# A change to a kernel

A Trainium2 kernel in Tile. Each change is traced through the code before it is run; then its result is given, and at the end why.

## The inputs

From the reference program:

~~~python
kernel_name = 'mk_adaln_d1_jaxref_r8_f4a0f6'
~~~

The reference program's inputs, by name, type and shape:

~~~text
L0_attn_x: float32 [2, 1024, 256]
L0_attn_Wq: float32 [256, 2048]
L0_attn_bq: float32 [2048]
L0_attn_Wk: float32 [256, 2048]
L0_attn_bk: float32 [2048]
L0_attn_Wv: float32 [256, 2048]
L0_attn_bv: float32 [2048]
L0_attn_Wo: float32 [2048, 256]
L0_attn_bo: float32 [256]
L0_ffn_wq_gate: int32 [704, 256]
L0_ffn_s_gate: float32 [704]
L0_ffn_wq_up: int32 [704, 256]
L0_ffn_s_up: float32 [704]
L0_ffn_wq_down: int32 [256, 704]
L0_ffn_s_down: float32 [256]
L0_c: float32 [2, 256]
L0_wmod: float32 [256, 1536]
~~~

## The kernel

This version passes the check below.

~~~python
from contextlib import ExitStack
import numpy as np
import concourse.bass as bass
import concourse.tile as tile
from concourse import mybir
from concourse.bass import ts
from concourse.masks import make_identity
from concourse._compat import with_exitstack
F32 = mybir.dt.float32
I32 = mybir.dt.int32
AF = mybir.ActivationFunctionType
ALU = mybir.AluOpType
PSUM = bass.MemoryType.PSUM
P = 128
B, S, D = 2, 1024, 256
H, DH = 16, 128
HID = 704
NT = S // P
KC = D // P
HG = 2
NG = H // HG
NF = (HID + P - 1) // P
QB = 512
NB = S // QB
EPS = 1e-5
ZERO_POINT = 128.0
SCALE = DH ** -0.5
MASKED = -1e37
FLT_MAX = float(np.finfo(np.float32).max)
@with_exitstack
def adaln_block(ctx: ExitStack, tc: tile.TileContext, a, cos_d, sin_d, out):
    nc = tc.nc
    pool = lambda name, bufs, **k: ctx.enter_context(tc.tile_pool(name=name, bufs=bufs, **k))
    const = pool("const", 1)
    small = pool("small", 6)
    xnp = pool("xn", 4)
    fpool = pool("f", 2)
    ps_a = pool("ps_a", 2, space=PSUM)
    ps_o = pool("ps_o", 1, space=PSUM)
    ps_y = pool("ps_y", 1, space=PSUM)
    ps_sc = pool("ps_sc", 2, space=PSUM)
    x = [const.tile([P, NT, D], F32, name=f"x{b}") for b in range(B)]
    x_d = a["L0_attn_x"]
    rows = xnp.tile([P, D], F32, tag="xn", name="rows")[:48, :P]
    rows_s = const.tile([2 + 2 * NF, P], F32, name="rows_s")
    row_c = xnp.tile([P, D], F32, tag="xn", name="row_c")[: B * KC, :P]
    R_BQ, R_BK, R_BV = 0, 16, 32
    R_SD, R_SG, R_SU = 0, 2, 2 + NF
    full = (HID // P) * P
    wmod = fpool.tile([P, KC, 6 * D], F32, tag="f", name="wmod")
    def load_wmod(eng, c0, c1):
        for k in range(KC):
            eng.dma_start(wmod[:, k, c0:c1], a["L0_wmod"][k * P : (k + 1) * P, c0:c1])
    nc.scalar.dma_start(row_c, a["L0_c"].rearrange("b (k p) -> (b k) p", p=P))
    load_wmod(nc.scalar, 0, 2 * D)
    for t in range(NT):
        nc.sync.dma_start(x[0][:, t, :], x_d[0, ts(t, P), :])
    ident = const.tile([P, P], F32, name="ident")
    make_identity(nc, ident)
    ones = const.tile([P, P], F32, name="ones")
    nc.gpsimd.memset(ones, 1.0)
    warm = const.tile([P, 1], F32, name="warm")
    nc.scalar.activation(warm, ones[:, :1], AF.Silu)
    for r, name in ((R_BQ, "L0_attn_bq"), (R_BK, "L0_attn_bk"), (R_BV, "L0_attn_bv")):
        nc.scalar.dma_start(rows[r : r + H, :], a[name].rearrange("(h p) -> h p", p=P))
    eps_t = const.tile([P, 1], F32, name="eps_t")
    nc.gpsimd.memset(eps_t, EPS)
    mask = const.tile([P, NT, P], F32, name="mask")
    nc.gpsimd.memset(mask, 0.0)
    nc.gpsimd.affine_select(
        out=mask[:, NT - 1, :],
        in_=mask[:, NT - 1, :],
        compare_op=ALU.is_ge,
        fill=MASKED,
        base=0,
        pattern=[[-1, P]],
        channel_multiplier=1,
    )
    nc.gpsimd.memset(rows_s, 0.0)
    cols = const.tile([P, 48], F32, name="cols")
    cols_s = const.tile([P, 2 + 2 * NF], F32, name="cols_s")
    modT = const.tile([P, 4, KC, B], F32, name="modT")
    gate = {
        (n, b): const.tile([P, D], F32, name=f"g{n}{b}") for n in ("a", "b") for b in range(B)
    }
    bo_bc = const.tile([P, D], F32, name="bo_bc")
    bvacc = const.tile([P, D], F32, name="bvacc")
    sc = const.tile([P, B, KC], F32, name="sc")
    def modulation(which):
        pm = ps_a.tile([P, 512], F32, tag="a", name=f"pm{which}")
        for n in range(2):
            m = 3 * (which // 2) + n
            for f in range(KC):
                at = (n * KC + f) * B
                for k in range(KC):
                    nc.tensor.matmul(
                        pm[:, at : at + B],
                        wmod[:, k, m * D + f * P : m * D + (f + 1) * P],
                        sc[:, :, k],
                        start=(k == 0),
                        stop=(k == KC - 1),
                    )
        pms[which] = pm
    pms = {}
    def shift_scale(which):
        nc.vector.tensor_copy(
            modT[:, which : which + 2].rearrange("p n f b -> p (n f b)"),
            pms[which][:, : 2 * KC * B],
        )
        nc.vector.tensor_scalar(modT[:, which + 1], modT[:, which + 1], 1.0, None, ALU.add)
    sc_bcs = []
    def gates(n, b):
        if not sc_bcs:
            t = fpool.tile([P, B, KC, P], F32, tag="f", name="sc_bc")
            for b_ in range(B):
                for k in range(KC):
                    nc.gpsimd.tensor_scalar(t[:, b_, k, :], ones, sc[:, b_, k : k + 1], None, ALU.mult)
            sc_bcs.append(t)
        m = {"a": 2, "b": 5}[n]
        pg = ps_a.tile([P, 512], F32, tag="a", name=f"pg_{n}{b}")
        for k in range(KC):
            nc.tensor.matmul(
                pg[:, :D],
                sc_bcs[0][:, b, k, :],
                wmod[:, k, m * D : (m + 1) * D],
                start=(k == 0),
                stop=(k == KC - 1),
            )
        sgn = xnp.tile([P, D], F32, tag="xn", name=f"sgn_{n}{b}")
        nc.vector.tensor_scalar(sgn, pg[:, :D], 0.0, 2.0, ALU.is_ge, ALU.mult)
        mag = xnp.tile([P, D], F32, tag="xn", name=f"mag_{n}{b}")
        nc.vector.tensor_scalar(mag, pg[:, :D], -1.0, None, ALU.mult)
        nc.vector.scalar_tensor_tensor(mag, pg[:, :D], 0.25, mag, ALU.max, ALU.max)
        nc.vector.scalar_tensor_tensor(gate[n, b], sgn, -1.0, mag, ALU.add, ALU.mult)
    def turn_rows(src, name):
        n = src.shape[0]
        pt = ps_a.tile([P, 512], F32, tag="a", name=f"pt_{name}")
        nc.tensor.transpose(pt[:, :n], src, ident[:n, :n])
        return pt[:, :n]
    hpool = pool("hT", 1)
    wpool = pool("w", 2)
    vpool = pool("v", 2)
    qkpool = pool("qk", 2)
    rot = pool("rot", 2)
    ppool = pool("p", 3)
    ptpool = pool("pT", 1)
    opool = pool("attnT", 2)
    cos_t = hpool.tile([P, S], F32, tag="cs0", name="cos_t")
    sin_t = hpool.tile([P, S], F32, tag="cs1", name="sin_t")
    stats = {}
    def ln_stats(b, name, t):
        if t == 0:
            stats[b, name] = (
                small.tile([P, NT, 2], F32, tag="mv", name=f"mv_{name}{b}", bufs=2),
                small.tile([P, NT], F32, tag="rstd", name=f"rstd_{name}{b}", bufs=2),
            )
        st = small.tile([P, 6], F32, tag="st", name=f"st_{name}{b}_{t}")
        nc.vector.bn_stats(st, x[b][:, t, :])
        nc.vector.bn_aggr(stats[b, name][0][:, t, :], st)
    def ln_sqrt(b, name, t0, t1):
        mv, rstd = stats[b, name]
        nc.scalar.activation(rstd[:, t0:t1], mv[:, t0:t1, 1], AF.Sqrt, bias=eps_t)
    xns = {}
    def ln_scale(b, name, blk):
        mv, rstd = stats[b, name]
        sl = ts(blk, 4)
        nc.vector.reciprocal(rstd[:, sl], rstd[:, sl])
        for t in range(4 * blk, 4 * blk + 4):
            xn = xnp.tile([P, D], F32, tag="xn", name=f"xn_{name}{b}_{t}")
            nc.vector.tensor_scalar(
                xn, x[b][:, t, :], mv[:, t, 0:1], rstd[:, t : t + 1], ALU.subtract, ALU.mult
            )
            xns[b, name, t] = xn
    def ln_turn(b, name, blk, which, dest):
        for f in range(KC):
            pt = ps_a.tile([P, 512], F32, tag="a", name=f"ptx_{name}{b}_{blk}_{f}")
            for j in range(4):
                nc.tensor.transpose(
                    pt[:, ts(j, P)], xns[b, name, 4 * blk + j][:, ts(f, P)], ident
                )
            nc.vector.tensor_scalar(
                dest[:, f, :],
                pt,
                modT[:, which + 1, f, b : b + 1],
                modT[:, which, f, b : b + 1],
                ALU.mult,
                ALU.add,
            )
    wT = {n: const.tile([P, KC, HID], F32, name=f"w{n}T") for n in ("gate", "up")}
    wdT = [const.tile([P, NF, D], F32, name=f"wdT{b}") for b in range(B)]
    deqs = {}
    def ffn_weight_load(n, r_s):
        raw = fpool.tile([P, NF, D], I32, tag="f", name=f"raw_{n}")
        src = a[f"L0_ffn_wq_{n}"]
        nc.scalar.dma_start(raw[:, : NF - 1, :], src[:full].rearrange("(c p) d -> p c d", p=P))
        nc.scalar.dma_start(raw[: HID - full, NF - 1, :], src[full:])
        deq = fpool.tile([P, NF, D], F32, tag="f", name=f"deq_{n}")
        for c in range(NF):
            m = min(P, HID - c * P)
            nc.gpsimd.tensor_scalar(
                deq[:m, c, :],
                raw[:m, c, :],
                -ZERO_POINT,
                cols_s[:m, r_s + c : r_s + c + 1],
                ALU.add,
                ALU.mult,
            )
        deqs[n] = deq
    def ffn_weight_turn(n, k):
        for c0, c1 in ((0, 4), (4, NF)):
            pt = ps_a.tile([P, 512], F32, tag="a", name=f"ptw_{n}{k}{c0}")
            for c in range(c0, c1):
                m = min(P, HID - c * P)
                nc.tensor.transpose(
                    pt[:, (c - c0) * P : (c - c0) * P + m], deqs[n][:m, c, ts(k, P)], ident[:m, :m]
                )
            w = min(c1 * P, HID) - c0 * P
            nc.scalar.copy(wT[n][:, k, c0 * P : c0 * P + w], pt[:, :w])
    def ffn_down_load():
        raw = fpool.tile([P, KC, HID], I32, tag="f", name="raw_down")
        nc.scalar.dma_start(raw, a["L0_ffn_wq_down"].rearrange("(k p) h -> p k h", p=P))
        deq = fpool.tile([P, KC, NF * P], F32, tag="f", name="deq_down")
        nc.gpsimd.memset(deq[:, :, HID:], 0.0)
        for k in range(KC):
            nc.gpsimd.tensor_scalar(
                deq[:, k, :HID],
                raw[:, k, :],
                -ZERO_POINT,
                cols_s[:, R_SD + k : R_SD + k + 1],
                ALU.add,
                ALU.mult,
            )
        deqs["down"] = deq
    def ffn_down_turn(c0):
        pt = ps_a.tile([P, 512], F32, tag="a", name=f"ptw_down{c0}")
        for c in range(c0, c0 + 2):
            for k in range(KC):
                nc.tensor.transpose(
                    pt[:, (c - c0) * D + k * P : (c - c0) * D + (k + 1) * P],
                    deqs["down"][:, k, ts(c, P)],
                    ident,
                )
        for b in range(B):
            nc.vector.tensor_tensor(
                wdT[b][:, c0 : c0 + 2, :],
                pt.rearrange("p (c d) -> p c d", c=2),
                gate["b", b].unsqueeze(1).to_broadcast([P, 2, D]),
                ALU.mult,
            )
    hT = {}
    def load_proj(b, g):
        w = {}
        for n in ("q", "k", "v"):
            t = wpool.tile([P, KC, HG * DH], F32, tag=f"w{n}", name=f"w{n}_{b}{g}")
            nc.sync.dma_start(
                t, a[f"L0_attn_W{n}"][:, ts(g, HG * DH)].rearrange("(k p) n -> p k n", p=P)
            )
            w[n] = t
        weights[b, g] = w
    def load_out(b, g):
        t = wpool.tile([P, HG, D], F32, tag="wo", name=f"wo_{b}{g}")
        nc.sync.dma_start(
            t, a["L0_attn_Wo"][ts(g, HG * DH), :].rearrange("(h p) d -> p h d", p=P)
        )
        if b == 0:
            for h in range(HG):
                c = R_BV + g * HG + h
                bw = small.tile([P, D], F32, tag="bw", name=f"bw_{g}{h}", bufs=2)
                nc.gpsimd.tensor_scalar(bw, t[:, h, :], cols[:, c : c + 1], None, ALU.mult)
                nc.gpsimd.tensor_tensor(bvacc, bvacc, bw, ALU.add)
        for h in range(HG):
            nc.gpsimd.tensor_tensor(t[:, h, :], t[:, h, :], gate["a", b], ALU.mult)
        weights[b, g]["o"] = t
    gbo = {}
    def bias_row():
        pb = ps_y.tile([P, 512], F32, tag="y", name="pbias")
        nc.tensor.matmul(pb[:, :D], ones, bvacc, start=True, stop=True)
        nc.vector.tensor_tensor(bo_bc, pb[:, :D], bo_bc, ALU.add)
        for b in range(B):
            gbo[b] = const.tile([P, D], F32, name=f"gbo{b}")
            nc.gpsimd.tensor_tensor(gbo[b], gate["a", b], bo_bc, ALU.mult)
    def add_bias(b, t):
        nc.gpsimd.tensor_tensor(x[b][:, t, :], x[b][:, t, :], gbo[b], ALU.add)
    vs, qks, outs, dens, rdens, probs, pTs = {}, {}, {}, {}, {}, {}, {}
    weights = {}
    def project_v(b, g, t):
        if t == 0:
            vs[b, g] = vpool.tile([P, NT, HG * DH], F32, tag="v", name=f"v_{b}{g}")
        pv = ps_a.tile([P, 512], F32, tag="a", name=f"pv_{b}{g}{t}")
        for j in range(2):
            n, r = divmod(t + j, QB // P)
            for k in range(KC):
                nc.tensor.matmul(
                    pv[:, ts(j, HG * DH)],
                    hT[b, n][:, k, ts(r, P)],
                    weights[b, g]["v"][:, k, :],
                    start=(k == 0),
                    stop=(k == KC - 1),
                )
        nc.scalar.copy(vs[b, g][:, t : t + 2, :].rearrange("p t d -> p (t d)"), pv)
    def project_qk(u, s, n):
        b, g, h = u
        head = g * HG + h
        if n == 0:
            qks[u, s] = qkpool.tile([P, S], F32, tag=f"{s}T", name=f"{s}T_{b}{g}{h}")
        dst = qks[u, s]
        pq = ps_a.tile([P, 512], F32, tag="a", name=f"p{s}_{b}{g}{h}{n}")
        for k in range(KC):
            nc.tensor.matmul(
                pq,
                weights[b, g][s][:, k, ts(h, DH)],
                hT[b, n][:, k, :],
                start=(k == 0),
                stop=(k == KC - 1),
            )
        c = (R_BQ if s == "q" else R_BK) + head
        sl, half = ts(n, QB), DH // 2
        r1 = rot.tile([P, QB], F32, tag="r1", name=f"r1_{s}{b}{g}{h}{n}")
        for to, of in ((slice(0, half), slice(half, DH)), (slice(half, DH), slice(0, half))):
            nc.scalar.activation(r1[to], pq[of], AF.Identity, bias=cols[of, c : c + 1])
        nc.vector.scalar_tensor_tensor(
            dst[:, sl], pq, cols[:, c : c + 1], cos_t[:, sl], ALU.add, ALU.mult
        )
        nc.gpsimd.tensor_tensor(r1, r1, sin_t[:, sl], ALU.mult)
        nc.gpsimd.tensor_tensor(dst[:, sl], dst[:, sl], r1, ALU.add)
    def score(u, i):
        b, g, h = u
        tag = f"{b}{g}{h}{i}"
        qT, kT = qks[u, "q"], qks[u, "k"]
        L = (i + 1) * P
        if i == 0:
            dens[u] = small.tile([P, NT], F32, tag="den", name=f"den_{tag}", bufs=3)
            rdens[u] = small.tile([P, NT], F32, tag="rden", name=f"rden_{tag}", bufs=3)
        ps = ps_sc.tile([P, S], F32, tag="sc", name=f"ps_{tag}")
        for c in range(0, L, 512):
            e = min(L, c + 512)
            nc.tensor.matmul(ps[:, c:e], qT[:, ts(i, P)], kT[:, c:e], start=True, stop=True)
        nmax = small.tile([P, 1], F32, tag="nmax", name=f"nmax_{tag}")
        nc.vector.tensor_tensor_reduce(
            ps[:, :L],
            ps[:, :L],
            mask[:, NT - 1 - i :, :].rearrange("p t k -> p (t k)"),
            -SCALE,
            FLT_MAX,
            ALU.add,
            ALU.min,
            nmax,
        )
        return ps, nmax
    def expo(u, i, ps, nmax):
        b, g, h = u
        tag = f"{b}{g}{h}{i}"
        L = (i + 1) * P
        p = ppool.tile([P, S], F32, tag="p", name=f"p_{tag}")
        nc.scalar.activation(
            p[:, :L], ps[:, :L], AF.Exp, bias=nmax, scale=-1.0, accum_out=dens[u][:, i : i + 1]
        )
        probs[u, i] = p
    t32 = [const.tile([P, 4, 4, 4 * (j + 1), 32], F32, name=f"t32_{j}") for j in range(NB)]
    def turned(u, i):
        b, g, h = u
        blk, j = divmod(i, 4)
        p = probs.pop((u, i))
        nc.vector.transpose(
            t32[blk][:, :, j, : i + 1, :].rearrange("p c k b -> p k c b"),
            p[:, : (i + 1) * P].rearrange("p (k c a) -> p k c a", c=4, a=32),
        )
        if j < 3:
            return
        pT = ptpool.tile(
            [P, 4, 4, 4 * (blk + 1), 32], F32, tag=f"pT{blk}", name=f"pT_{b}{g}{h}{blk}"
        )
        pTs[u, blk] = pT
        for c in range(4):
            for r in range(4):
                nc.sync.dma_start(pT[ts(c, 32), r], t32[blk][ts(r, 32), c])
    pos = {}
    def values(u, blk, k0, k1):
        b, g, h = u
        if blk == 0 and k0 == 0:
            outs[u] = opool.tile([P, S], F32, tag="o", name=f"o_{b}{g}{h}")
        if k0 == 0:
            pos[u, blk] = ps_o.tile([P, 512], F32, tag="o", name=f"po_{b}{g}{h}{blk}")
        po = pos[u, blk]
        last = 4 * blk + 3
        pT = pTs[u, blk].rearrange("p r i k b -> p i r k b")
        for k in range(k0, k1):
            off = max(0, k - 4 * blk)
            nc.tensor.matmul(
                po[:, off * P :],
                vs[b, g][:, k, ts(h, DH)],
                pT[:, off:, :, k, :],
                start=(k == 0),
                stop=(k == last),
            )
        if k1 == last + 1:
            nc.scalar.copy(outs[u][:, ts(blk, QB)], po)
    def project_out(u, t):
        b, g, h = u
        if t % 4 == 0:
            nc.vector.reciprocal(rdens[u][:, t : t + 4], dens[u][:, t : t + 4])
        py = ps_y.tile([P, 512], F32, tag="y", name=f"py_{b}{g}{h}{t}")
        nc.tensor.matmul(
            py[:, :D], outs[u][:, ts(t, P)], weights[b, g]["o"][:, h, :], start=True, stop=True
        )
        nc.vector.scalar_tensor_tensor(
            x[b][:, t, :], py[:, :D], rdens[u][:, t : t + 1], x[b][:, t, :], ALU.mult, ALU.add
        )
    h2s, gTs = {}, {}
    def new_h2(b, blk):
        tag = (f"hT{blk}", f"cs{blk}")[b]
        h2s[b, blk] = hpool.tile([P, KC, QB], F32, tag=tag, name=f"h2_{b}{blk}")
        return h2s[b, blk]
    def hidden(b, blk, c):
        if c == 0:
            gTs[b, blk] = fpool.tile([P, NF, QB], F32, tag="f", name=f"gT_{b}{blk}")
        m = min(P, HID - c * P)
        pg = ps_sc.tile([P, S], F32, tag="sc", name=f"pgu_{b}{blk}{c}")
        for j, n in enumerate(("gate", "up")):
            for k in range(KC):
                nc.tensor.matmul(
                    pg[:m, ts(j, QB)],
                    wT[n][:, k, c * P : c * P + m],
                    h2s[b, blk][:, k, :],
                    start=(k == 0),
                    stop=(k == KC - 1),
                )
        sg = ppool.tile([P, QB], F32, tag="p", name=f"sg_{b}{blk}{c}")
        nc.scalar.activation(sg[:m], pg[:m, :QB], AF.Silu)
        nc.vector.tensor_tensor(gTs[b, blk][:m, c, :], sg[:m], pg[:m, QB:], ALU.mult)
    def down(b, blk, j):
        t = blk * 4 + j
        pd = ps_y.tile([P, 512], F32, tag="y", name=f"pd_{b}{t}")
        for c in range(NF):
            m = min(P, HID - c * P)
            nc.tensor.matmul(
                pd[:, :D],
                gTs[b, blk][:m, c, ts(j, P)],
                wdT[b][:m, c, :],
                start=(c == 0),
                stop=(c == NF - 1),
            )
        yo = rot.tile([P, D], F32, tag="r1", name=f"yo_{b}{t}")
        nc.vector.tensor_tensor(yo, pd[:, :D], x[b][:, t, :], ALU.add)
        nc.sync.dma_start(out[b, ts(t, P), :], yo)
    units = [(b, g, h) for b in range(B) for g in range(NG) for h in range(HG)]
    N = len(units)
    def extras(n, i):
        if n == 0 and i in (4, 6):
            gates("a", i // 2 - 2)
            if i == 4:
                load_out(0, 0)
        if n == 1 and i in (1, 4):
            gates("b", i // 4)
        if n == 1 and i == 7:
            modulation(2)
            shift_scale(2)
        if n == 2 and i == 1:
            nc.vector.tensor_copy(cols_s, turn_rows(rows_s, "rows_s"))
        if n == 2 and i == 4:
            nc.gpsimd.dma_start(
                x[1], x_d[1].rearrange("(t p) d -> p t d", p=P)
            )
        if n == 3 and i == 2:
            ffn_weight_load("gate", R_SG)
        if n == 4 and i in (1, 5):
            ffn_weight_turn("gate", i // 4)
        if n == 5 and i == 2:
            ffn_weight_load("up", R_SU)
        if n == 6 and i in (1, 5):
            ffn_weight_turn("up", i // 4)
        if n == 7 and i == 2:
            ffn_down_load()
        if n == 8 and i in (1, 3, 5):
            ffn_down_turn(i - 1)
        if n == 13:
            ln_stats(1, "a", i)
        if n == 14 and i == 1:
            ln_sqrt(1, "a", 0, NT)
        if n == 14 and i in (3, 6):
            ln_scale(1, "a", i // 3 - 1)
        if n == 14 and i in (5, 7):
            blk = i // 2 - 2
            hT[1, blk] = hpool.tile([P, KC, QB], F32, tag=f"hT{blk}", name=f"hT1_{blk}")
            ln_turn(1, "a", blk, 0, hT[1, blk])
        if n == 14 and i == 2:
            bias_row()
        if n == 15:
            add_bias(0, i)
        if n == 20:
            add_bias(1, i)
        if n == 28:
            ln_stats(0, "b", i)
        if n == 29 and i == 1:
            ln_sqrt(0, "b", 0, NT)
        if n == 30 and i in (4, 6):
            ln_scale(0, "b", i // 2 - 2)
        if n == 30 and i in (5, 7):
            blk = i // 2 - 2
            ln_turn(0, "b", blk, 2, new_h2(0, blk))
    with tc.manual_schedule():
        load_proj(0, 0)
        for t_d, t in ((cos_d, cos_t), (sin_d, sin_t)):
            nc.scalar.dma_start(t[:, :QB], t_d[:, :QB])
        pc = turn_rows(row_c, "row_c")
        nc.scalar.activation(sc.rearrange("p b k -> p (b k)"), pc, AF.Silu)
        for t in range(4):
            ln_stats(0, "a", t)
        ln_sqrt(0, "a", 0, 4)
        modulation(0)
        pr = turn_rows(rows, "rows")
        for t in range(4, 6):
            ln_stats(0, "a", t)
        ln_scale(0, "a", 0)
        for blk in range(NB):
            hT[0, blk] = hpool.tile([P, KC, QB], F32, tag=f"hT{blk}", name=f"hT0_{blk}")
        shift_scale(0)
        nc.vector.tensor_copy(cols, pr)
        ln_turn(0, "a", 0, 0, hT[0, 0])
        for s in ("q", "k"):
            project_qk(units[0], s, 0)
        for t in range(6, NT):
            ln_stats(0, "a", t)
        ln_sqrt(0, "a", 4, NT)
        ln_scale(0, "a", 1)
        ln_turn(0, "a", 1, 0, hT[0, 1])
        for t_d, t in ((cos_d, cos_t), (sin_d, sin_t)):
            nc.sync.dma_start(t[:, QB:], t_d[:, QB:])
        load_wmod(nc.sync, 2 * D, 6 * D)
        for s in ("q", "k"):
            project_qk(units[0], s, 1)
        for t in (0, 2):
            project_v(0, 0, t)
        nc.gpsimd.memset(bvacc, 0.0)
        for t in t32:
            nc.gpsimd.memset(t, 0.0)
        nc.gpsimd.dma_start(rows_s[R_SD : R_SD + 2, :], a["L0_ffn_s_down"].rearrange("(k p) -> k p", p=P))
        for r, name in ((R_SG, "L0_ffn_s_gate"), (R_SU, "L0_ffn_s_up")):
            nc.gpsimd.dma_start(rows_s[r : r + NF - 1, :], a[name][:full].rearrange("(k p) -> k p", p=P))
            nc.gpsimd.dma_start(
                rows_s[r + NF - 1 : r + NF, : HID - full],
                a[name][full:].rearrange("(k p) -> k p", k=1),
            )
        nc.gpsimd.dma_start(
            bo_bc, a["L0_attn_bo"].rearrange("(o d) -> o d", o=1).to_broadcast([P, D])
        )
        for n, u in enumerate(units):
            b, g, h = u
            prev = units[n - 1] if n else None
            nxt = units[n + 1] if n + 1 < N else None
            nb, ng = (b, g + 1) if g + 1 < NG else (b + 1, 0)
            more = nb < B
            for i in range(NT):
                ps, nmax = score(u, i)
                if i >= 1:
                    turned(u, i - 1)
                elif prev:
                    turned(prev, NT - 1)
                expo(u, i, ps, nmax)
                if i < 4 and n > 1:
                    project_out(units[n - 2], 4 + i)
                if i >= 4 and prev:
                    project_out(prev, i - 4)
                if i in (1, 3, 4, 6) and nxt:
                    project_qk(nxt, *{1: ("q", 0), 3: ("k", 0), 4: ("q", 1), 6: ("k", 1)}[i])
                if i in (5, 6) and prev:
                    values(prev, 1, 4 * (i - 5), 4 * (i - 4))
                if i == 7:
                    values(u, 0, 0, 4)
                if i in (0, 2):
                    if h == 0:
                        project_v(b, g, 4 + i)
                    elif more:
                        project_v(nb, ng, i)
                extras(n, i)
                if i == 3 and h == 0 and more:
                    load_proj(nb, ng)
                if i == 5 and h == 1 and more:
                    load_out(nb, ng)
        u, prev = units[-1], units[-2]
        turned(u, 7)
        for c in range(4):
            hidden(0, 0, c)
            project_out(prev, 4 + c)
            project_out(u, c)
        values(u, 1, 0, 8)
        hidden(0, 0, 4)
        for t in range(4, NT):
            project_out(u, t)
            if t == 5:
                hidden(0, 0, 5)
        hidden(0, 1, 0)
        for t in range(NT):
            ln_stats(1, "b", t)
        ln_sqrt(1, "b", 0, NT)
        ln_scale(1, "b", 0)
        for c in range(1, NF):
            hidden(0, 1, c)
            if c < 5:
                down(0, 0, c - 1)
        ln_turn(1, "b", 0, 2, new_h2(1, 0))
        ln_scale(1, "b", 1)
        for c in range(NF):
            hidden(1, 0, c)
            if c in (1, 2, 3, 4):
                down(0, 1, c - 1)
        ln_turn(1, "b", 1, 2, new_h2(1, 1))
        for c in range(NF):
            hidden(1, 1, c)
            if c in (1, 2, 3, 4):
                down(1, 0, c - 1)
        for j in range(4):
            down(1, 1, j)
_INS = [
    "L0_attn_x", "L0_attn_Wq", "L0_attn_bq", "L0_attn_Wk", "L0_attn_bk", "L0_attn_Wv",
    "L0_attn_bv", "L0_attn_Wo", "L0_attn_bo", "L0_ffn_wq_gate", "L0_ffn_s_gate",
    "L0_ffn_wq_up", "L0_ffn_s_up", "L0_ffn_wq_down", "L0_ffn_s_down", "L0_c", "L0_wmod",
]
def _rotary_tables():
    f = np.float32
    inv = f(1.0) / f(10000.0) ** (np.arange(0, DH, 2, dtype=f) / f(DH))
    pos = np.outer(np.arange(S, dtype=f), inv).T
    cos, sin = np.cos(pos), np.sin(pos)
    return (
        np.ascontiguousarray(np.concatenate([cos, cos]).astype(f)),
        np.ascontiguousarray(np.concatenate([-sin, sin]).astype(f)),
    )
def kernel(**inputs):
    import concourse.bacc as bacc
    from concourse.bass_utils import run_bass_kernel_spmd
    nc = bacc.Bacc(
        "TRN2", target_bir_lowering=False, num_devices=1, dynamic_dma_scratch_size=4096
    )
    arrays, args = {}, {}
    def given(name, v):
        v = np.ascontiguousarray(v)
        arrays[name] = v
        return nc.dram_tensor(name, v.shape, mybir.dt.from_np(v.dtype), kind="ExternalInput").ap()
    for name in _INS:
        args[name] = given(f"in_{name}", inputs[name])
    cos, sin = _rotary_tables()
    cos_d, sin_d = given("rotary_cos", cos), given("rotary_sin", sin)
    out = nc.dram_tensor("out_0", (B, S, D), F32, kind="ExternalOutput").ap()
    with tile.TileContext(nc) as tc:
        adaln_block(tc, args, cos_d, sin_d, out)
    r = run_bass_kernel_spmd(nc, [arrays], core_ids=[0])
    return r.results[0]["out_0"]
~~~

## The check

Each version is built for the chip and then run in the instruction-level simulator with its race detector on. The run must end, and the outputs must be finite and agree with the reference within bounds. A version can fail by a data race, a semaphore race, a deadlock, NaN or inf, wrong values, a read of memory that it has not written, or a refusal by the build. The simulator fills memory that was never written with NaN and refuses most reads of bytes that still belong to an earlier tile. Tile gives a tile its slot at its first write; tiles of one tag take their slots in the order in which the code first writes them, while other ready work may be reordered; a deadlock over slots is found when the kernel is built.

## Change 1, to the kernel above

~~~diff
--- before.py
+++ after.py
@@ -48,13 +48,13 @@
     R_SD, R_SG, R_SU = 0, 2, 2 + NF
     full = (HID // P) * P
     wmod = fpool.tile([P, KC, 6 * D], F32, tag="f", name="wmod")
-    def load_wmod(eng, c0, c1):
-        for k in range(KC):
-            eng.dma_start(wmod[:, k, c0:c1], a["L0_wmod"][k * P : (k + 1) * P, c0:c1])
+    def load_x(b, t, eng):
+        eng.dma_start(x[b][:, t, :], x_d[b, ts(t, P), :])
     nc.scalar.dma_start(row_c, a["L0_c"].rearrange("b (k p) -> (b k) p", p=P))
-    load_wmod(nc.scalar, 0, 2 * D)
-    for t in range(NT):
-        nc.sync.dma_start(x[0][:, t, :], x_d[0, ts(t, P), :])
+    for k in range(KC):
+        load_x(0, 2 * k, nc.sync)
+        load_x(0, 2 * k + 1, nc.sync)
+        nc.sync.dma_start(wmod[:, k, : 2 * D], a["L0_wmod"][k * P : (k + 1) * P, : 2 * D])
     ident = const.tile([P, P], F32, name="ident")
     make_identity(nc, ident)
     ones = const.tile([P, P], F32, name="ones")
@@ -62,7 +62,7 @@
     warm = const.tile([P, 1], F32, name="warm")
     nc.scalar.activation(warm, ones[:, :1], AF.Silu)
     for r, name in ((R_BQ, "L0_attn_bq"), (R_BK, "L0_attn_bk"), (R_BV, "L0_attn_bv")):
-        nc.scalar.dma_start(rows[r : r + H, :], a[name].rearrange("(h p) -> h p", p=P))
+        nc.gpsimd.dma_start(rows[r : r + H, :], a[name].rearrange("(h p) -> h p", p=P))
     eps_t = const.tile([P, 1], F32, name="eps_t")
     nc.gpsimd.memset(eps_t, EPS)
     mask = const.tile([P, NT, P], F32, name="mask")
@@ -86,13 +86,15 @@
     bo_bc = const.tile([P, D], F32, name="bo_bc")
     bvacc = const.tile([P, D], F32, name="bvacc")
     sc = const.tile([P, B, KC], F32, name="sc")
-    def modulation(which):
-        pm = ps_a.tile([P, 512], F32, tag="a", name=f"pm{which}")
+    def modulation(which, half=()):
+        if which not in pms:
+            pms[which] = ps_a.tile([P, 512], F32, tag="a", name=f"pm{which}")
+        pm = pms[which]
         for n in range(2):
             m = 3 * (which // 2) + n
             for f in range(KC):
                 at = (n * KC + f) * B
-                for k in range(KC):
+                for k in range(KC) if not half else half:
                     nc.tensor.matmul(
                         pm[:, at : at + B],
                         wmod[:, k, m * D + f * P : m * D + (f + 1) * P],
@@ -100,22 +102,21 @@
                         start=(k == 0),
                         stop=(k == KC - 1),
                     )
-        pms[which] = pm
-    pms = {}
     def shift_scale(which):
         nc.vector.tensor_copy(
             modT[:, which : which + 2].rearrange("p n f b -> p (n f b)"),
             pms[which][:, : 2 * KC * B],
         )
         nc.vector.tensor_scalar(modT[:, which + 1], modT[:, which + 1], 1.0, None, ALU.add)
+    pms = {}
     sc_bcs = []
+    def spread():
+        t = fpool.tile([P, B, KC, P], F32, tag="f", name="sc_bc")
+        for b in range(B):
+            for k in range(KC):
+                nc.gpsimd.tensor_scalar(t[:, b, k, :], ones, sc[:, b, k : k + 1], None, ALU.mult)
+        sc_bcs.append(t)
     def gates(n, b):
-        if not sc_bcs:
-            t = fpool.tile([P, B, KC, P], F32, tag="f", name="sc_bc")
-            for b_ in range(B):
-                for k in range(KC):
-                    nc.gpsimd.tensor_scalar(t[:, b_, k, :], ones, sc[:, b_, k : k + 1], None, ALU.mult)
-            sc_bcs.append(t)
         m = {"a": 2, "b": 5}[n]
         pg = ps_a.tile([P, 512], F32, tag="a", name=f"pg_{n}{b}")
         for k in range(KC):
@@ -161,11 +162,12 @@
         mv, rstd = stats[b, name]
         nc.scalar.activation(rstd[:, t0:t1], mv[:, t0:t1, 1], AF.Sqrt, bias=eps_t)
     xns = {}
-    def ln_scale(b, name, blk):
+    def ln_scale(b, name, blk, part=range(4)):
         mv, rstd = stats[b, name]
         sl = ts(blk, 4)
-        nc.vector.reciprocal(rstd[:, sl], rstd[:, sl])
-        for t in range(4 * blk, 4 * blk + 4):
+        if 0 in part:
+            nc.vector.reciprocal(rstd[:, sl], rstd[:, sl])
+        for t in (4 * blk + j for j in part):
             xn = xnp.tile([P, D], F32, tag="xn", name=f"xn_{name}{b}_{t}")
             nc.vector.tensor_scalar(
                 xn, x[b][:, t, :], mv[:, t, 0:1], rstd[:, t : t + 1], ALU.subtract, ALU.mult
@@ -186,36 +188,37 @@
                 ALU.mult,
                 ALU.add,
             )
-    wT = {n: const.tile([P, KC, HID], F32, name=f"w{n}T") for n in ("gate", "up")}
+    wT = {n: const.tile([P, KC, full], F32, name=f"w{n}T") for n in ("gate", "up")}
+    w_last = const.tile([P, KC, P], F32, name="w_lastT")
     wdT = [const.tile([P, NF, D], F32, name=f"wdT{b}") for b in range(B)]
-    deqs = {}
-    def ffn_weight_load(n, r_s):
-        raw = fpool.tile([P, NF, D], I32, tag="f", name=f"raw_{n}")
-        src = a[f"L0_ffn_wq_{n}"]
-        nc.scalar.dma_start(raw[:, : NF - 1, :], src[:full].rearrange("(c p) d -> p c d", p=P))
-        nc.scalar.dma_start(raw[: HID - full, NF - 1, :], src[full:])
-        deq = fpool.tile([P, NF, D], F32, tag="f", name=f"deq_{n}")
-        for c in range(NF):
+    raws, deqs = {}, {}
+    def ffn_weight_load(n, c):
+        if c == 0:
+            raws[n] = fpool.tile([P, NF, D], I32, tag="f", name=f"raw_{n}")
+        m = min(P, HID - c * P)
+        nc.scalar.dma_start(raws[n][:m, c, :], a[f"L0_ffn_wq_{n}"][c * P : c * P + m])
+    def ffn_weight_scale(n, c):
+        if c == 0:
+            deqs[n] = fpool.tile([P, NF, D], F32, tag="f", name=f"deq_{n}")
+        m = min(P, HID - c * P)
+        r = (R_SG if n == "gate" else R_SU) + c
+        nc.gpsimd.tensor_scalar(
+            deqs[n][:m, c, :], raws[n][:m, c, :], -ZERO_POINT, cols_s[:m, r : r + 1], ALU.add, ALU.mult
+        )
+    def ffn_weight_turn(n, k, c0):
+        pt = ps_a.tile([P, 512], F32, tag="a", name=f"ptw_{n}{k}{c0}")
+        c1 = min(c0 + 4, NF)
+        for c in range(c0, c1):
             m = min(P, HID - c * P)
-            nc.gpsimd.tensor_scalar(
-                deq[:m, c, :],
-                raw[:m, c, :],
-                -ZERO_POINT,
-                cols_s[:m, r_s + c : r_s + c + 1],
-                ALU.add,
-                ALU.mult,
-            )
-        deqs[n] = deq
-    def ffn_weight_turn(n, k):
-        for c0, c1 in ((0, 4), (4, NF)):
-            pt = ps_a.tile([P, 512], F32, tag="a", name=f"ptw_{n}{k}{c0}")
-            for c in range(c0, c1):
-                m = min(P, HID - c * P)
-                nc.tensor.transpose(
-                    pt[:, (c - c0) * P : (c - c0) * P + m], deqs[n][:m, c, ts(k, P)], ident[:m, :m]
-                )
-            w = min(c1 * P, HID) - c0 * P
-            nc.scalar.copy(wT[n][:, k, c0 * P : c0 * P + w], pt[:, :w])
+            nc.tensor.transpose(
+                pt[:, (c - c0) * P : (c - c0) * P + m], deqs[n][:m, c, ts(k, P)], ident[:m, :m]
+            )
+        w = min(c1 * P, full) - c0 * P
+        nc.scalar.copy(wT[n][:, k, c0 * P : c0 * P + w], pt[:, :w])
+        if c1 == NF:
+            m = HID - full
+            at = 0 if n == "gate" else m
+            nc.scalar.copy(w_last[:, k, at : at + m], pt[:, w : w + m])
     def ffn_down_load():
         raw = fpool.tile([P, KC, HID], I32, tag="f", name="raw_down")
         nc.scalar.dma_start(raw, a["L0_ffn_wq_down"].rearrange("(k p) h -> p k h", p=P))
@@ -248,15 +251,19 @@
                 ALU.mult,
             )
     hT = {}
+    def new_hT(b, blk):
+        hT[b, blk] = hpool.tile([P, KC, QB], F32, tag=f"hT{blk}", name=f"hT{b}_{blk}")
+        return hT[b, blk]
+    def load_w(b, g, n):
+        t = wpool.tile([P, KC, HG * DH], F32, tag=f"w{n}", name=f"w{n}_{b}{g}")
+        nc.sync.dma_start(
+            t, a[f"L0_attn_W{n}"][:, ts(g, HG * DH)].rearrange("(k p) n -> p k n", p=P)
+        )
+        weights[b, g][n] = t
     def load_proj(b, g):
-        w = {}
+        weights[b, g] = {}
         for n in ("q", "k", "v"):
-            t = wpool.tile([P, KC, HG * DH], F32, tag=f"w{n}", name=f"w{n}_{b}{g}")
-            nc.sync.dma_start(
-                t, a[f"L0_attn_W{n}"][:, ts(g, HG * DH)].rearrange("(k p) n -> p k n", p=P)
-            )
-            w[n] = t
-        weights[b, g] = w
+            load_w(b, g, n)
     def load_out(b, g):
         t = wpool.tile([P, HG, D], F32, tag="wo", name=f"wo_{b}{g}")
         nc.sync.dma_start(
@@ -273,7 +280,7 @@
         weights[b, g]["o"] = t
     gbo = {}
     def bias_row():
-        pb = ps_y.tile([P, 512], F32, tag="y", name="pbias")
+        pb = ps_a.tile([P, 512], F32, tag="a", name="pbias")
         nc.tensor.matmul(pb[:, :D], ones, bvacc, start=True, stop=True)
         nc.vector.tensor_tensor(bo_bc, pb[:, :D], bo_bc, ALU.add)
         for b in range(B):
@@ -395,11 +402,18 @@
             )
         if k1 == last + 1:
             nc.scalar.copy(outs[u][:, ts(blk, QB)], po)
-    def project_out(u, t):
+    banks = [(ps_y, "y"), (ps_o, "o"), (ps_a, "a"), (ps_a, "a")]
+    turn = [0]
+    def bank(name):
+        pool, tag = banks[turn[0] % 4]
+        turn[0] += 1
+        return pool.tile([P, 512], F32, tag=tag, name=name)
+    def project_out(u, t, late=False):
         b, g, h = u
         if t % 4 == 0:
             nc.vector.reciprocal(rdens[u][:, t : t + 4], dens[u][:, t : t + 4])
-        py = ps_y.tile([P, 512], F32, tag="y", name=f"py_{b}{g}{h}{t}")
+        name = f"py_{b}{g}{h}{t}"
+        py = bank(name) if late else ps_y.tile([P, 512], F32, tag="y", name=name)
         nc.tensor.matmul(
             py[:, :D], outs[u][:, ts(t, P)], weights[b, g]["o"][:, h, :], start=True, stop=True
         )
@@ -411,26 +425,37 @@
         tag = (f"hT{blk}", f"cs{blk}")[b]
         h2s[b, blk] = hpool.tile([P, KC, QB], F32, tag=tag, name=f"h2_{b}{blk}")
         return h2s[b, blk]
-    def hidden(b, blk, c):
+    def hidden(b, blk, c, late=True):
         if c == 0:
             gTs[b, blk] = fpool.tile([P, NF, QB], F32, tag="f", name=f"gT_{b}{blk}")
-        m = min(P, HID - c * P)
-        pg = ps_sc.tile([P, S], F32, tag="sc", name=f"pgu_{b}{blk}{c}")
-        for j, n in enumerate(("gate", "up")):
+        last = c == NF - 1
+        if late:
+            pg = ps_sc.tile([P, S], F32, tag="sc", name=f"pgu_{b}{blk}{c}")
+            pgs = [pg[:, ts(j, QB)] for j in range(2)]
+        else:
+            pgs = [
+                ps_a.tile([P, 512], F32, tag="a", name=f"pgu_{b}{blk}{c}{j}") for j in range(2 - last)
+            ]
+        for pg, n in zip(pgs, ("gate",) if last else ("gate", "up")):
             for k in range(KC):
                 nc.tensor.matmul(
-                    pg[:m, ts(j, QB)],
-                    wT[n][:, k, c * P : c * P + m],
+                    pg,
+                    w_last[:, k, :] if last else wT[n][:, k, ts(c, P)],
                     h2s[b, blk][:, k, :],
                     start=(k == 0),
                     stop=(k == KC - 1),
                 )
         sg = ppool.tile([P, QB], F32, tag="p", name=f"sg_{b}{blk}{c}")
-        nc.scalar.activation(sg[:m], pg[:m, :QB], AF.Silu)
-        nc.vector.tensor_tensor(gTs[b, blk][:m, c, :], sg[:m], pg[:m, QB:], ALU.mult)
+        if last:
+            m = HID - full
+            nc.scalar.activation(sg[m:], pgs[0][:m], AF.Silu)
+            nc.vector.tensor_tensor(gTs[b, blk][:m, c, :], sg[m:], pgs[0][m:], ALU.mult)
+        else:
+            nc.scalar.activation(sg, pgs[0], AF.Silu)
+            nc.vector.tensor_tensor(gTs[b, blk][:, c, :], sg, pgs[1], ALU.mult)
     def down(b, blk, j):
         t = blk * 4 + j
-        pd = ps_y.tile([P, 512], F32, tag="y", name=f"pd_{b}{t}")
+        pd = bank(f"pd_{b}{t}")
         for c in range(NF):
             m = min(P, HID - c * P)
             nc.tensor.matmul(
@@ -457,33 +482,35 @@
             shift_scale(2)
         if n == 2 and i == 1:
             nc.vector.tensor_copy(cols_s, turn_rows(rows_s, "rows_s"))
-        if n == 2 and i == 4:
-            nc.gpsimd.dma_start(
-                x[1], x_d[1].rearrange("(t p) d -> p t d", p=P)
-            )
-        if n == 3 and i == 2:
-            ffn_weight_load("gate", R_SG)
-        if n == 4 and i in (1, 5):
-            ffn_weight_turn("gate", i // 4)
-        if n == 5 and i == 2:
-            ffn_weight_load("up", R_SU)
-        if n == 6 and i in (1, 5):
-            ffn_weight_turn("up", i // 4)
+        if n == 2:
+            load_x(1, i, nc.gpsimd)
+        for name, n0 in (("gate", 3), ("up", 5)):
+            if n == n0 and i < NF:
+                ffn_weight_load(name, i)
+            if n == n0 and 0 < i <= NF:
+                ffn_weight_scale(name, i - 1)
+            if n in (n0 + 1, n0 + 2) and i in (5, 7):
+                ffn_weight_turn(name, n - n0 - 1, 2 * (i - 5))
         if n == 7 and i == 2:
             ffn_down_load()
-        if n == 8 and i in (1, 3, 5):
-            ffn_down_turn(i - 1)
+        if (n, i) in ((8, 5), (8, 7), (9, 5)):
+            ffn_down_turn(4 * (n - 8) + i - 5)
         if n == 13:
             ln_stats(1, "a", i)
         if n == 14 and i == 1:
             ln_sqrt(1, "a", 0, NT)
-        if n == 14 and i in (3, 6):
-            ln_scale(1, "a", i // 3 - 1)
-        if n == 14 and i in (5, 7):
-            blk = i // 2 - 2
-            hT[1, blk] = hpool.tile([P, KC, QB], F32, tag=f"hT{blk}", name=f"hT1_{blk}")
-            ln_turn(1, "a", blk, 0, hT[1, blk])
-        if n == 14 and i == 2:
+        for m, b, name in ((14, 1, "a"), (30, 0, "b")):
+            if n == m and 2 <= i < 6:
+                ln_scale(b, name, 0, (i - 2,))
+            if n == m and i in (6, 7):
+                if i == 6:
+                    dest = new_hT(1, 0) if b else new_h2(0, 0)
+                    ln_turn(b, name, 0, 0 if b else 2, dest)
+                ln_scale(b, name, 1, ((0, 1), (2, 3))[i - 6])
+            if n == m + 1 and i == 0:
+                dest = new_hT(1, 1) if b else new_h2(0, 1)
+                ln_turn(b, name, 1, 0 if b else 2, dest)
+        if n == 13 and i == 5:
             bias_row()
         if n == 15:
             add_bias(0, i)
@@ -493,50 +520,55 @@
             ln_stats(0, "b", i)
         if n == 29 and i == 1:
             ln_sqrt(0, "b", 0, NT)
-        if n == 30 and i in (4, 6):
-            ln_scale(0, "b", i // 2 - 2)
-        if n == 30 and i in (5, 7):
-            blk = i // 2 - 2
-            ln_turn(0, "b", blk, 2, new_h2(0, blk))
     with tc.manual_schedule():
-        load_proj(0, 0)
+        pc = turn_rows(row_c, "row_c")
+        nc.scalar.activation(sc.rearrange("p b k -> p (b k)"), pc, AF.Silu)
+        weights[0, 0] = {}
+        load_w(0, 0, "q")
+        load_w(0, 0, "k")
         for t_d, t in ((cos_d, cos_t), (sin_d, sin_t)):
             nc.scalar.dma_start(t[:, :QB], t_d[:, :QB])
-        pc = turn_rows(row_c, "row_c")
-        nc.scalar.activation(sc.rearrange("p b k -> p (b k)"), pc, AF.Silu)
+        for t in range(4, NT):
+            load_x(0, t, nc.sync)
+        load_w(0, 0, "v")
+        for t_d, t in ((cos_d, cos_t), (sin_d, sin_t)):
+            nc.sync.dma_start(t[:, QB:], t_d[:, QB:])
+        for k in range(KC):
+            nc.sync.dma_start(
+                wmod[:, k, 2 * D :], a["L0_wmod"][k * P : (k + 1) * P, 2 * D :]
+            )
+        spread()
+        nc.gpsimd.memset(bvacc, 0.0)
+        for t in t32:
+            nc.gpsimd.memset(t, 0.0)
         for t in range(4):
             ln_stats(0, "a", t)
         ln_sqrt(0, "a", 0, 4)
-        modulation(0)
+        for k in range(KC):
+            modulation(0, (k,))
         pr = turn_rows(rows, "rows")
-        for t in range(4, 6):
-            ln_stats(0, "a", t)
         ln_scale(0, "a", 0)
-        for blk in range(NB):
-            hT[0, blk] = hpool.tile([P, KC, QB], F32, tag=f"hT{blk}", name=f"hT0_{blk}")
         shift_scale(0)
         nc.vector.tensor_copy(cols, pr)
-        ln_turn(0, "a", 0, 0, hT[0, 0])
-        for s in ("q", "k"):
-            project_qk(units[0], s, 0)
-        for t in range(6, NT):
+        ln_turn(0, "a", 0, 0, new_hT(0, 0))
+        for t in range(4, NT):
             ln_stats(0, "a", t)
         ln_sqrt(0, "a", 4, NT)
         ln_scale(0, "a", 1)
-        ln_turn(0, "a", 1, 0, hT[0, 1])
-        for t_d, t in ((cos_d, cos_t), (sin_d, sin_t)):
-            nc.sync.dma_start(t[:, QB:], t_d[:, QB:])
-        load_wmod(nc.sync, 2 * D, 6 * D)
+        for s in ("q", "k"):
+            project_qk(units[0], s, 0)
+        ln_turn(0, "a", 1, 0, new_hT(0, 1))
         for s in ("q", "k"):
             project_qk(units[0], s, 1)
         for t in (0, 2):
             project_v(0, 0, t)
-        nc.gpsimd.memset(bvacc, 0.0)
-        for t in t32:
-            nc.gpsimd.memset(t, 0.0)
-        nc.gpsimd.dma_start(rows_s[R_SD : R_SD + 2, :], a["L0_ffn_s_down"].rearrange("(k p) -> k p", p=P))
+        nc.gpsimd.dma_start(
+            rows_s[R_SD : R_SD + 2, :], a["L0_ffn_s_down"].rearrange("(k p) -> k p", p=P)
+        )
         for r, name in ((R_SG, "L0_ffn_s_gate"), (R_SU, "L0_ffn_s_up")):
-            nc.gpsimd.dma_start(rows_s[r : r + NF - 1, :], a[name][:full].rearrange("(k p) -> k p", p=P))
+            nc.gpsimd.dma_start(
+                rows_s[r : r + NF - 1, :], a[name][:full].rearrange("(k p) -> k p", p=P)
+            )
             nc.gpsimd.dma_start(
                 rows_s[r + NF - 1 : r + NF, : HID - full],
                 a[name][full:].rearrange("(k p) -> k p", k=1),
@@ -572,6 +604,8 @@
                         project_v(b, g, 4 + i)
                     elif more:
                         project_v(nb, ng, i)
+                if not nxt and 1 <= i < 7:
+                    hidden(0, 0, i - 1, late=False)
                 extras(n, i)
                 if i == 3 and h == 0 and more:
                     load_proj(nb, ng)
@@ -580,31 +614,30 @@
         u, prev = units[-1], units[-2]
         turned(u, 7)
         for c in range(4):
-            hidden(0, 0, c)
-            project_out(prev, 4 + c)
-            project_out(u, c)
+            hidden(0, 1, c)
+            project_out(prev, 4 + c, late=True)
+            project_out(u, c, late=True)
         values(u, 1, 0, 8)
-        hidden(0, 0, 4)
+        hidden(0, 1, 4)
         for t in range(4, NT):
-            project_out(u, t)
-            if t == 5:
-                hidden(0, 0, 5)
-        hidden(0, 1, 0)
+            project_out(u, t, late=True)
+        hidden(0, 1, 5)
         for t in range(NT):
             ln_stats(1, "b", t)
         ln_sqrt(1, "b", 0, NT)
+        down(0, 0, 0)
         ln_scale(1, "b", 0)
-        for c in range(1, NF):
-            hidden(0, 1, c)
-            if c < 5:
-                down(0, 0, c - 1)
+        down(0, 0, 1)
+        down(0, 0, 2)
         ln_turn(1, "b", 0, 2, new_h2(1, 0))
+        down(0, 0, 3)
         ln_scale(1, "b", 1)
         for c in range(NF):
             hidden(1, 0, c)
+            if c == 0:
+                ln_turn(1, "b", 1, 2, new_h2(1, 1))
             if c in (1, 2, 3, 4):
                 down(0, 1, c - 1)
-        ln_turn(1, "b", 1, 2, new_h2(1, 1))
         for c in range(NF):
             hidden(1, 1, c)
             if c in (1, 2, 3, 4):
~~~

### Trace

1. Hunks in order.
 - Loads: `load_x` replaces `load_wmod`. x tiles 0..3 and `wmod[:, k, : 2 * D]` go on sync, and the bias rows go on gpsimd.
 - `modulation(which, half)` can issue one k per call into a PSUM tile kept in `pms`.
 - `spread` fills `sc_bc` early (tag "f").
 - `ln_scale` takes `part`.
 - `wT` shrinks to 640 columns, and `w_last` holds the last 64 columns of gate and up.
 - FFN weight load, scale and turn become per-chunk (tag "f", `ps_a`).
 - `new_hT`, `load_w`. `bias_row` moves to `ps_a`.
 - `bank` rotates ps_y, ps_o, ps_a, ps_a.
 - `hidden` gets a `ps_a` form and a merged last chunk.
 - `extras` is rescheduled. The prologue and tail are reordered.

2. Loads. KC = 2, so k = 0 loads x tiles 0, 1 and k = 1 loads 2, 3. The prologue loads 4..7 before `ln_stats` reads them. Columns 0..511 of wmod come first and `2 * D :` follows before `gates`. `spread` runs after `sc` is written by the Silu. At n = 2, `load_x(1, i, nc.gpsimd)` covers i = 0..7, ahead of n = 13. Every byte has a writer before its reader.

3. `modulation(0, (k,))`, run by hand. Columns are `at` = 0, 2, 4, 6 for (n,f) = (0,0), (0,1), (1,0), (1,1). With k = 0, all four matmuls carry start=True and stop=False in one bank on all partitions.
 - The Trainium skill's PSUM page states that a first matmul clears the written bits of the whole 2 KiB bank over its quadrants, not only of its own columns.
 - After `at` = 0, the bits of columns 0-1 are set. The start at `at` = 2 clears them, and so on. After the k = 0 pass only columns 6-7 have bits set.
 - The k = 1 pass has start=False. Columns 0..5 find clear bits and are overwritten with the k = 1 part alone; only 6-7 add.
 
 So both shift halves and the f = 0 scale lose half of their contraction. On a chip the result is finite but wrong in `modT`, and reaches every normalised row through `ln_turn(0, "a", ...)`. The old code finished both k values of one group before the next start. This is a value fault on a chip, if the program runs.

4. `ln_scale` parts. Part (0,) includes the reciprocal of all four columns. Parts (1,), (2,), (3,) skip it. For block 1, part (0, 1) does it once and (2, 3) skips it. `xn` has four slots, and block 0 is turned at i = 6 before block 1 is scaled, so those slots free in order. The new hT tile for block 0 at n = 14, i = 6 follows the last read of `hT[0, 0]` by k,0 at i = 3. Block 1 at n = 15, i = 0 follows k,1 at i = 6. Sound.

5. Tag "f" has `fpool = pool("f", 2)`: two slots. First writes in order: wmod, sc_bc, raw_gate, deq_gate, raw_up, deq_up, raw_down, deq_down, then the gT tiles.
 - raw_gate: n = 3, i = 0; wmod was last read at n = 1, i = 7. deq_gate: n = 3, i = 1; sc_bc was last read by `gates("b", 1)` at n = 1, i = 4. Both free.
 - `ffn_weight_turn(name, n - n0 - 1, 2 * (i - 5))` for gate: k = 0 at n = 4 (i = 5, 7) and k = 1 at n = 5 (i = 5, 7). So deq_gate is read until n = 5, i = 7.
 - raw_up: n = 5, i = 0, takes raw_gate's slot, whose last reader was the scale at n = 3, i = 6.
 - deq_up: `ffn_weight_scale("up", 0)` at n = 5, i = 1. The slots hold raw_up and deq_gate. It must wait for the transposes at n = 5, i = 7.

6. Does that wait close a cycle, with engines in the code's order inside `tc.manual_schedule()`?
 - GpSimd stops at n = 5, i = 1 in `extras`. The two operations of `project_qk(q, 0)` at i = 1 are already issued ahead of it. Those of i = 3 (k,0), i = 4 (q,1) and i = 6 are behind it.
 - `r1` has `rot = pool("rot", 2)`. The i = 3 tile takes one slot, and the i = 4 tile takes the one of i = 1. The i = 6 tile needs the i = 3 tile released, whose reader `nc.gpsimd.tensor_tensor(r1, r1, sin_t...)` is stuck. So ScalarE stops at the i = 6 activation into `r1`.
 - Behind it on ScalarE, still in i = 6, `values(prev, 1, 4, 8)` ends with `nc.scalar.copy(outs[u][:, ts(blk, QB)], po)`. It does not issue, so the single `ps_o` slot stays taken.
 - TensorE at i = 7: `score` can run, then `values(u, 0, 0, 4)` needs a new `po` in `ps_o`, which has one slot. It waits for that copy.
 - The gate transposes of k = 1, c0 = 4 stand in `extras(5, 7)`, behind `values`. They are what GpSimd waits for.
 
 GpSimd waits on TensorE, TensorE on ScalarE, ScalarE on GpSimd: a cycle.

7. The same shape recurs at n = 7, i = 2: `nc.gpsimd.memset(deq[:, :, HID:], 0.0)` needs deq_up's slot, while `ffn_weight_turn("up", 1, ...)` reads deq_up at n = 7, i = 5 and 7. In the old code the gate turns ended in n = 4 and the up turns in n = 6, before the next writer.

8. `bias_row` at n = 13, i = 5. In the loop, `extras(n, i)` stands before `load_out(nb, ng)` at i = 5, h = 1. At n = 13, g = 6, so `load_out(0, 7)` comes after. `bvacc` then lacks the two heads of group 7 when the matmul reads it. Previously n = 14, i = 2 followed it. A second value fault wherever bv is nonzero for those heads.

9. Merged last chunk. `w_last` columns 0..63 come from gate and 64..127 from up, each with its k. `pt[:, w : w + m]` is 128..191, the 64 columns of chunk 5. Silu reads PSUM partitions 0..63 and writes `sg[64:]`; the multiply takes `sg[64:]` and PSUM partitions 64..127, one PSUM input. `down` reads only `[:64]` of chunk 5. Legal and written.

10. Tail. `hidden(0, 0, 0..5)` at n = 31 reads `h2s[0, 0]` made at n = 30, i = 6. gT_10 follows all four `down(0, 0, *)`, so its slot frees. `ffn_down_turn` gives c0 = 0, 2, 4. No inversion here.

11. Weighing. The half-k modulation (on a chip) and the early bias row each give finite wrong results, but only in a program that runs. The slot inversion on tag "f" is met at build, ahead of any value. It depends on the manual schedule keeping each engine in code order, which the printed lines suggest but do not spell out. The forecast is a deadlock, with wrong values second.

Verdict before the run: it deadlocks (chance of passing: 3 in 100).

### Result

The version deadlocked.

~~~text
DeadlockException: Deadlock detected!
Tile deq_up_1398 (needed by I-1399, InstTensorScalarPtr from kernel.py::205) is waiting for a slot of tag 'f' of pool 'f' (bufs=2); all of that tag's slots are held by deq_gate_978, raw_up_1375.
Tile r1_k0301_1528 (needed by I-1529, InstActivation from kernel.py::327) is waiting for a slot of tag 'r1' of pool 'rot' (bufs=2); all of that tag's slots are held by r1_k0300_1432, r1_q0301_1472.
Tile po_0210_1552 (needed by I-1553, InstMatmult from kernel.py::396) is waiting for a slot of tag 'o' of pool 'ps_o' (bufs=1); all of that tag's slots are held by po_0201_1491.
If the tiles on a line above must be live at the same time, raise bufs= for their tag or give some of them another tag.
  line 677, in kernel: with tile.TileContext(nc) as tc:
~~~

## Trying a fix

Steps 5 and 6: deq_up lacks a slot of tag "f" beside deq_gate and raw_up, so r1_k0301 and po_0210 wait. Up must start at n = 6, which moves down too (step 7). Steps 3 and 8 hide behind it and are mended.

~~~diff
--- before.py
+++ after.py
@@ -485,5 +485,5 @@
         if n == 2:
             load_x(1, i, nc.gpsimd)
-        for name, n0 in (("gate", 3), ("up", 5)):
+        for name, n0 in (("gate", 3), ("up", 6)):
             if n == n0 and i < NF:
                 ffn_weight_load(name, i)
@@ -492,8 +492,8 @@
             if n in (n0 + 1, n0 + 2) and i in (5, 7):
                 ffn_weight_turn(name, n - n0 - 1, 2 * (i - 5))
-        if n == 7 and i == 2:
+        if n == 9 and i == 2:
             ffn_down_load()
-        if (n, i) in ((8, 5), (8, 7), (9, 5)):
-            ffn_down_turn(4 * (n - 8) + i - 5)
+        if (n, i) in ((10, 5), (10, 7), (11, 5)):
+            ffn_down_turn(4 * (n - 10) + i - 5)
         if n == 13:
             ln_stats(1, "a", i)
@@ -511,5 +511,5 @@
                 dest = new_hT(1, 1) if b else new_h2(0, 1)
                 ln_turn(b, name, 1, 0 if b else 2, dest)
-        if n == 13 and i == 5:
+        if n == 13 and i == 6:
             bias_row()
         if n == 15:
@@ -545,6 +545,5 @@
             ln_stats(0, "a", t)
         ln_sqrt(0, "a", 0, 4)
-        for k in range(KC):
-            modulation(0, (k,))
+        modulation(0)
         pr = turn_rows(rows, "rows")
         ln_scale(0, "a", 0)
~~~

deq_gate is last read at n = 5, deq_up is first written at n = 6 and last read at n = 8, and deq_down follows at n = 9. The down turns end at n = 11, long before gT at n = 31. Both k values of a modulation group now run together, and bias_row follows load_out(0, 7). No tile grows. The main risk is an unseen slot wait in the new tail, where ps_a and ps_o serve several users. Chance of passing: 87 in 100.

The patched version passed the check.

The run confirms that the slot order is cured: the version built and passed the check, though it was not run on a chip. "Up must start at n = 6" is too strong: with all four gate turns back in n = 4, the start at n = 5 would also do. The patch gives up the half-k modulation and starts up one unit later. Marking only the bank's first matmul as the start might keep the halves. No run tested the modulation or bias hunk alone.

## Why change 1 failed

A tile of a full tag waits at its first write for a release, and under the manual schedule an engine holds back all that stands behind that write. So the last read of the tile whose slot is needed must not stand, on any engine, behind work that waits, directly or through other engines, for that write or for anything held back behind it. This follows from the two slots of tag "f" and each engine's order under the manual schedule, which the message bears out. In the first kernel the gate turns ended in n = 4, ahead of the load at n = 5, and the up turns ended in n = 6, ahead of `ffn_down_load`.

On a chip. The build stops while the instructions are being ordered, so no program exists and nothing reaches a chip.

The trace in hindsight. Steps 5 and 6 decided it, and the message bears them out. A false detail, in step 3: "reaches every normalised row through `ln_turn(0, "a", ...)`". That call serves batch 0 only; batch 1 reads the same shift and scale through ln_turn for b = 1, and the "b" norms read modT from `modulation(2)`, which ran both k per group. Step 11's order of each engine was an inference that the result settles. The second inversion (step 7), the half-k sums (step 3) and the early bias row (step 8) were never run as faults, since the build stopped first. The patched version mends all three: its up turns end at n = 8, before deq_down at n = 9, `modulation(0)` runs both k per group, and `bias_row` follows `load_out(0, 7)`.

To carry over. When a change splits or delays the reads of a tile in a pool with few slots, list the first write of the next tile of that tag and the last read of the tile whose slot it needs, then follow what stands behind that write on its engine.
